# A change to a kernel

A Trainium2 kernel in raw Bass. Each change is traced through the code before it is run; then its result is given, and at the end why.

## The inputs

From the reference program:

~~~python
kernel_name = 'mk_perceiver_d1_seqx_r8_b6b185'
~~~

The reference program's inputs, by name, type and shape:

~~~text
x: float32 [16, 32, 512]
ctx_4096: float32 [16, 512, 512]
L0_xattn_W_lin1: float32 [64, 256]
L0_xattn_b_lin1: float32 [64]
L0_xattn_W_lin2: float32 [64, 256]
L0_xattn_b_lin2: float32 [64]
L0_xattn_W_conv1: float32 [32, 64]
L0_xattn_W_conv2: float32 [64, 64]
L0_xattn_W_conv3: float32 [32, 128]
L0_attn_norm_w: float32 [512]
L0_attn_in_proj_w: float32 [18560, 512]
L0_attn_conv_w: float32 [10240, 4]
L0_attn_conv_b: float32 [10240]
L0_attn_dt_bias: float32 [128]
L0_attn_A_log: float32 [128]
L0_attn_Dp: float32 [128]
L0_attn_gnorm_w: float32 [8192]
L0_attn_out_proj_w: float32 [512, 8192]
L0_ffn_w1q: float32 [1376, 128]
L0_ffn_a1: float32 [2, 512]
L0_ffn_b1: float32 [1376, 2]
L0_ffn_w3q: float32 [1376, 128]
L0_ffn_a3: float32 [2, 512]
L0_ffn_b3: float32 [1376, 2]
L0_ffn_w2q: float32 [512, 344]
L0_ffn_a2: float32 [2, 1376]
L0_ffn_b2: float32 [512, 2]
~~~

## The kernel

This version passes the check below. Parts that the changes do not touch are left out, as marked.

~~~python
from contextlib import ExitStack
import concourse.bass as bass
from concourse import mybir
F32 = mybir.dt.float32
F16 = mybir.dt.float16
BF16 = mybir.dt.bfloat16
I32 = mybir.dt.int32
ALU = mybir.AluOpType
ACT = mybir.ActivationFunctionType
X = mybir.AxisListType.X
B, S, D = 16, 32, 512
N = D
C = S
NT = N // 128
M = 4
K = 10
HALF = K // 2
BITS = 10
LEAD = HALF
PTS = 3
SUBS = 15
GROUPS = 12
GP = PTS * SUBS
PADN = GP * GROUPS
NSUB = (N - LEAD) // PTS + 2
GC = 32 * SUBS
RES = 3
RUNS = (0, 0, LEAD), (LEAD + 1, LEAD, N)
EXT = (LEAD + 1) * K + N + HALF - 1
# ... lines 30 to 33 left out
TOK = B * S
TT = TOK // 128
DT = D // 128
# ... lines 37 to 65 left out
def chain(eng, sem):
    count = [0]
    def link(ins):
        count[0] += 1
        ins.then_inc(sem, 1)
        eng.wait_ge(sem, count[0])
        return ins
    return link
def norm_and_keys(nc, io, scratch, mv_key, st_key, keys_in, weights, latn, fixed):
    with ExitStack() as ctx:
# ... lines 76 to 78 left out
        def sem(name):
            used.append(ctx.enter_context(nc.semaphore(name)))
            return used[-1]
# ... lines 82 to 94 left out
        P64 = B * N // 128
        A = sb("A", [128, 4, 3, P64], I32)
# ... lines 97 to 118 left out
        q_out = sem("q_out")
# ... lines 120 to 134 left out
        def load_keys(eng, m):
            for r in range(2):
                row = scratch["pk"][m, 2 * r:2 * r + 2, :].rearrange("(r h) (b n) -> r (h b) n", h=2, b=B)
                for tile, at in ((mv_key, 32 * m + r), (st_key, 32 * m + 2 + r)):
                    eng.dma_start(tile[at:at + 1, :, :, 0:N].rearrange("r h b n -> r (h b) n"), row).then_inc(keys_in, 16)
        @block.sync
        def _(sp):
# ... lines 142 to 149 left out
            sp.dma_start(scratch["q"], ci[:, :]).then_inc(q_out, 16)
            sp.wait_ge(q_out, 16)
# ... lines 152 to 199 left out
        def _(dve):
# ... lines 201 to 207 left out
            link(v.tensor_tensor(d, cmax, cmin, ALU.subtract))
# ... lines 209 to 211 left out
            for whole, high, low in ((d, dh, dl), (s, sh, sl)):
                link(v.tensor_scalar(high.bitcast(I32), whole.bitcast(I32), -4096, None, ALU.bitwise_and))
                link(v.tensor_tensor(low, whole, high, ALU.subtract))
            link(v.tensor_tensor(t0, sh, dh, ALU.mult))
            link(v.tensor_scalar(e, t0, -1.0, 1023.0, ALU.mult, ALU.add))
            for a, b in ((sh, dl), (sl, dh), (sl, dl)):
                link(v.tensor_tensor(t1, a, b, ALU.mult))
                link(v.tensor_tensor(e, e, t1, ALU.subtract))
            link(v.tensor_tensor(t1, e, r, ALU.mult))
            link(v.tensor_tensor(s, s, t1, ALU.add))
            link(v.tensor_scalar(cv[:, :], co[:, :], cmin, s, ALU.subtract, ALU.mult))
# ... lines 223 to 225 left out
            link(v.tensor_tensor(cf[:, :], cf[:, :], cg[:, :], ALU.subtract))
# ... lines 227 to 236 left out
            for t in range(4):
                last = v.tensor_scalar(latn[:, t, :], lat[:, t, :], mv[:, t, 0:1], rstd[:, t:t + 1],
                                       ALU.subtract, ALU.mult)
# ... lines 240 to 272 left out
            flat = A[:, :, :, :].rearrange("p m k i -> p (m k i)")
            flat2 = A2[:, :, :, :].rearrange("p m k i -> p (m k i)")
            for shift, mask in ((16, 0x030000FF), (8, 0x0300F00F), (4, 0x030C30C3), (2, 0x09249249)):
                link(v.scalar_tensor_tensor(flat2, flat, shift, flat, ALU.logical_shift_left, ALU.bitwise_or))
                link(v.tensor_scalar(flat, flat2, mask, None, ALU.bitwise_and))
# ... lines 278 to 289 left out
            for l, W in enumerate(weights):
# ... lines 291 to 299 left out
                link(v.tensor_tensor(copies[:, C:2 * C], both[:, l, :], coarse[:, l, :], ALU.subtract))
# ... lines 301 to 307 left out
def ranks(nc, io, scratch, rank, mv_key, st_key, keys_in):
    with ExitStack() as ctx:
# ... lines 310 to 312 left out
        def sem(name):
            used.append(ctx.enter_context(nc.semaphore(name)))
            return used[-1]
        sign = sb("sign", [128, 4, N], F16)
        less = sb("less", [128, 4, N], F16)
        tally = sb("tally", [128, 2, B, NT])
# ... lines 319 to 327 left out
        def _(pe):
# ... lines 329 to 331 left out
            for b in range(B):
# ... lines 333 to 345 left out
        def _(dve):
            v = nc.vector
            with dve.Fori(0, B) as b:
                for t in range(NT):
                    for m in (1, 3):
                        dve.wait_ge(compared, b * (M * NT) + (t * M + m + 1))
                        dve.wait_ge(counted, b * (2 * NT) + (2 * t + m // 2 + 1))
                        v.tensor_scalar(less[:, (2 * t + m // 2) % 4, :], diff[:, t % 2, m, :], 0.0, 0.0, ALU.is_lt,
                                        ALU.add, accum_out=rank[:, bass.ds(b + m * B, 1), t]).then_inc(counted, 1)
            dve.wait_ge(signed, B * 2 * NT + 4)
            v.tensor_scalar(rank[:, :, :].rearrange("p (a c) t -> p a c t", a=2)[:, :, 0:B, :], tally[:, :, :, :],
                            -0.5, (N - 1) / 2.0, ALU.mult, ALU.add).then_inc(scaled, 1)
        @block.scalar
        def _(act):
            with act.Fori(0, B) as b:
# ... lines 361 to 364 left out
                        nc.scalar.activation(sign[:, (2 * t + m // 2) % 4, :], diff[:, t % 2, m, :], ACT.Sign,
                                             accum_out=tally[:, m // 2, bass.ds(b, 1), t]).then_inc(signed, 1)
def inverse_root(v, link, out, var, root, tmp):
    link(v.reciprocal(out, root))
    link(v.tensor_tensor(tmp, out, out, ALU.mult))
    link(v.tensor_tensor(tmp, tmp, var, ALU.mult))
    link(v.tensor_scalar(tmp, tmp, -0.5, 1.5, ALU.mult, ALU.add))
    return link(v.tensor_tensor(out, out, tmp, ALU.mult))
def split16(v, link, high, low, whole):
    link(v.tensor_copy(high, whole))
    return link(v.tensor_tensor(low, whole, high, ALU.subtract))
def steps(eng, step, T, U):
    for s in list(range(U)):
        step(s % U, lambda lag, s=s: (s - lag, (s - lag) // U) if 0 <= s - lag < T else None)
    with eng.Fori(1, T // U) as i:
        for k in range(U):
            step(k, lambda lag, k=k: (i * U + (k - lag), i + (k - lag) // U))
    for s in range(T, T + U):
        step(s % U, lambda lag, s=s: (s - lag, (s - lag) // U) if 0 <= s - lag < T else None)
def gather_windows(nc, io, scratch, layer, O, feats, runs, perm, rank, fixed):
    with ExitStack() as ctx:
        def sb(name, shape, dt=F32):
            return ctx.enter_context(nc.sbuf_tensor(name + layer, shape, dt))
        used = []
        def sem(name):
            used.append(ctx.enter_context(nc.semaphore(name + "_gw" + layer)))
            return used[-1]
        H2 = EXT // 2
        ident, rep, place = (fixed[name] for name in ("ident", "rep", "place"))
        fb = sb("fb", [32, 2, N])
        t16 = sb("t16", [128, 2, NT * C], F16)
        l16 = sb("l16", [128, 2, NT * C], F16)
        onehot = sb("onehot", [128, 2, M * NT, EXT], F16)
        apart = sb("apart", [128, 3, EXT], F16)
        minus_rank = sb("minus_rank", [128, M * B, NT])
        unit = sb("unit_g", [128, 1])
        ext = sb("ext", [128, 4, EXT])
        cen = sb("cen", [128, 4, PADN])
        cen16 = sb("cen16", [128, 4, PADN], F16)
        QT = sb("QT", [128, 4, GROUPS, GC], F16)
        ptok = ctx.enter_context(nc.psum_tensor("ptok" + layer, [128, 2, 512], F32))
        pcen = ctx.enter_context(nc.psum_tensor("pcen" + layer, [128, 2, 512], F32))
        pext = ctx.enter_context(nc.psum_tensor("pext" + layer, [128, 2, 2, 512], F32))
        zeroed = sem("zeroed")
        f_in = [sem("f_in0"), sem("f_in1")]
        f_used = sem("f_used")
        tokens_out = sem("tokens_out")
        t16_ready = sem("t16_ready")
        l16_ready = sem("l16_ready")
        hot_ready = sem("hot_ready")
        rank_turned = sem("rank_turned")
        apart_ready = sem("apart_ready")
        late_hot = sem("late_hot")
        gathered = sem("gathered")
        ext_ready = sem("ext_ready")
        cen_ready = sem("cen_ready")
        q_v = sem("q_v")
        q_out = [sem(f"q_out{k}") for k in range(4)]
        QV = PTS + 1
        HOT = 10
        LATE = M * NT - HOT
        SL = 128 // O
        QO = 16 * (M + 2)
        ZEROS = 6
        ctx.callback(clear, nc, used)
        block = ctx.enter_context(nc.Block())
        def rows(tile, k, at, *dims):
            one = tile[:, k, at:at + 1]
# ... lines 433 to 438 stand in the diff
            c16 = scratch["c16"].rearrange("(m c) (s a x) -> m s c a x", m=2, s=SL, x=PADN)
            a = bass.ds(r * (4 // SL) + k // SL, 1)
            eng.dma_start(c16[m, k % SL][:, a, :].rearrange("c a x -> c (a x)"),
                          cen16[m * C:(m + 1) * C, k, :]).then_inc(q_out[k], 16)
        def store_windows(eng, k, r, m):
            q16 = scratch["q16"].rearrange("(c m) (e a g s x) -> m e s c a g x", m=M, e=SL // 2, g=GROUPS, s=2, x=GC)
            a = bass.ds(r * (4 // SL) + k // SL, 1)
            eng.dma_start(q16[m, k % SL // 2, k % 2][:, a, :, :].rearrange("c a g x -> c (a g) x"),
                          QT[m * C:(m + 1) * C, k, :, :]).then_inc(q_out[k], 16)
        @block.sync
        def _(sp):
            def step(k, at):
                if at(0):
                    b, i = at(0)
                    sp.wait_ge(f_used, b + 1)
                    for s0, n0, n1 in runs:
                        sp.dma_start(fb[:, k % 2, n0:n1], feats[k * C:(k + 1) * C, bass.ds(i, 1), s0:s0 + n1 - n0]
                                     .rearrange("c b n -> c (b n)")).then_inc(f_in[k % 2], 16)
                if at(2):
                    (b, r), k2 = at(2), (k - 2) % 4
                    sp.wait_ge(cen_ready, b + 3)
                    for m in range(2):
                        store_centre(sp, k2, r, m)
                if at(3):
                    (b, r), k3 = at(3), (k - 3) % 4
                    sp.wait_ge(q_v, b * QV + 5 * QV)
                    for m in range(M // 2 if late(b) else M):
                        store_windows(sp, k3, r, m)
            steps(sp, step, B, 4)
            for k in range(4):
                sp.wait_ge(q_out[k], QO * (B // 4) + QO)
        @block.gpsimd
        def _(pool):
            for tile in (cen, cen16):
                nc.gpsimd.memset(tile[:, :, LEAD:LEAD + 1], 0.0).then_inc(zeroed, 1)
                nc.gpsimd.memset(tile[:, :, N + 1:PADN], 0.0).then_inc(zeroed, 1)
            turns = QT[:, :, :, :].rearrange("p k g x -> p k (g x)").rearrange("p k (w x) -> p k w x", x=32 * RES)
            nc.gpsimd.memset(turns[:, :, :, PTS * K * RES:], 0.0).then_inc(zeroed, 1)
            nc.gpsimd.memset(turns[:, :, NSUB // RES:, 0:PTS * K * RES], 0.0).then_inc(zeroed, 1)
# ... lines 478 to 483 stand in the diff
            v.memset(unit[:, :], 1.0).then_inc(rank_turned, 1)
            v.tensor_scalar(minus_rank[:, :, :], rank[:, :, :], -1.0, None, ALU.mult).then_inc(rank_turned, 1)
            dve.sem_inc(l16_ready, 2)
            dve.sem_inc(q_v, 4 * QV)
            def step(k, at):
                if at(0):
                    (b, _), h = at(0), k % 2
                    dve.wait_ge(gathered, b + 1)
                    if not first(b):
                        dve.wait_ge(t16_ready, b + 1)
                        v.tensor_tensor(l16[:, h, :], ptok[:, h, 0:NT * C], t16[:, h, :],
                                        ALU.subtract).then_inc(l16_ready, 1)
                    for mt in range(HOT):
                        if first(b) and mt == HOT // 2:
                            dve.wait_ge(t16_ready, b + 1)
                            v.tensor_tensor(l16[:, h, :], ptok[:, h, 0:NT * C], t16[:, h, :],
                                            ALU.subtract).then_inc(l16_ready, 1)
                        v.tensor_scalar(onehot[:, h, mt, :], place[:, :],
                                        rank[:, bass.ds(b + perm[mt // NT] * B, 1), mt % NT], None,
                                        ALU.is_equal).then_inc(hot_ready, 1)
                if at(1):
                    (b, i), k = at(1), (k - 1) % 4
                    dve.wait_ge(zeroed, ZEROS)
                    dve.wait_ge(ext_ready, b + 3)
# ... lines 508 to 519 stand in the diff
                                    rows(cen, k, 0, (1, PTS), (0, K), (PTS, 2)), ALU.subtract).then_inc(q_v, 1)
            steps(dve, step, B, 4)
        @block.tensor
        def _(pe):
            pe.sem_inc(f_used, 2)
            pe.sem_inc(gathered, 2)
            def step(k, at):
                if at(0):
                    (b, i), h = at(0), k % 2
                    pe.wait_ge(f_in[h], (i * 32 + 16 * (k // 2 + 1)) * len(runs))
                    pe.wait_ge(l16_ready, b + 1)
                    pe.wait_ge(cen_ready, b + 1)
                    for t in range(NT):
                        last = nc.tensor.matmul(ptok[:, h, t * C:(t + 1) * C], fb[:, h, t * 128:(t + 1) * 128],
                                                ident[:, :], start=True, stop=True)
                    last.then_inc(tokens_out, 1)
                    nc.tensor.matmul(pcen[:, h, 0:N], rep[:, :], fb[:, h, :], start=True, stop=True).then_inc(f_used, 1)
                if at(1):
                    (b, _), k = at(1), (k - 1) % 4
                    h = k % 2
                    pe.wait_ge(l16_ready, b + 3)
                    pe.wait_ge(hot_ready, b * HOT + HOT)
                    pe.wait_ge(late_hot, b * LATE + LATE)
                    pe.wait_ge(ext_ready, b + 1)
                    for e in range(2):
                        for n in range(2 * NT):
                            half, t = (t16, l16)[n // NT], n % NT
                            for m in range(M):
                                last = nc.tensor.matmul(pext[m * C:(m + 1) * C, h, e, 0:H2],
                                                        half[:, h, t * C:(t + 1) * C],
                                                        onehot[:, h, m * NT + t, e * H2:(e + 1) * H2],
                                                        start=n == 0, stop=n == 2 * NT - 1)
                    last.then_inc(gathered, 1)
            steps(pe, step, B, 4)
        @block.scalar
        def _(act):
            act.sem_inc(cen_ready, 2)
            act.sem_inc(ext_ready, 2)
            act.wait_ge(zeroed, ZEROS)
            act.wait_ge(rank_turned, 2)
            def distance(b, j):
                mt = HOT + j
                nc.scalar.activation(apart[:, j % 3, :], place[:, :], ACT.Abs,
                                     bias=minus_rank[:, bass.ds(b + perm[mt // NT] * B, 1), mt % NT])\
                    .then_inc(apart_ready, 1)
            def hots(b, h, j0, j1):
                if j0 == 0:
                    distance(b, 0)
                for j in range(j0, j1):
                    if j + 1 < LATE:
                        act.wait_ge(late_hot, b * LATE + max(j - 1, 0))
                        distance(b, j + 1)
                    act.wait_ge(apart_ready, b * LATE + (j + 1))
                    nc.scalar.activation(onehot[:, h, HOT + j, :], apart[:, j % 3, :], ACT.Relu, scale=-1.0,
                                         bias=unit[:, :]).then_inc(late_hot, 1)
            def step(k, at):
                if at(0):
# ... lines 577 to 582 left out
                    nc.scalar.activation(t16[:, h, :], ptok[:, h, 0:NT * C], ACT.Copy).then_inc(t16_ready, 1)
# ... lines 584 to 586 left out
                if at(1):
                    (b, _), k1 = at(1), (k - 1) % 4
                    act.wait_ge(gathered, b + 3)
                    act.wait_ge(q_v, b * QV + QV)
                    nc.scalar.activation(ext[:, k1, :].rearrange("p (e x) -> p e x", e=2), pext[:, k1 % 2, :, 0:H2],
                                         ACT.Copy).then_inc(ext_ready, 1)
                if at(0):
# ... lines 594 to 596 left out
                    act.wait_ge(q_out[k], i * QO + QO)
                    act.wait_ge(q_v, b * QV + QV)
                    for s0, n0, n1 in RUNS:
                        nc.scalar.activation(cen16[:, k, s0:s0 + n1 - n0], pcen[:, h, n0:n1], ACT.Copy)
                        last = nc.scalar.activation(cen[:, k, s0:s0 + n1 - n0], pcen[:, h, n0:n1], ACT.Copy)
                    last.then_inc(cen_ready, 1)
                if at(3) and late(at(3)[0]):
                    (b, r), k3 = at(3), (k - 3) % 4
                    act.wait_ge(q_v, b * QV + 5 * QV)
                    for m in range(M // 2, M):
                        store_windows(act, k3, r, m)
            steps(act, step, B, 4)
def window_attention(nc, io, scratch, layer, O, W, hmax, stat):
    T = B * GROUPS
# ... lines 611 to 616 left out
    BW = 32 * SEG
    PB = 512 // BW
    NBK = -(-SUBS // PB)
    with ExitStack() as ctx:
# ... lines 621 to 625 left out
        def sem(name):
            used.append(ctx.enter_context(nc.semaphore(name + "_wa" + layer)))
            return used[-1]
        maskL = sb("maskL", [128, 128], F16)
        maskR = sb("maskR", [128, GC], F16)
        QX = sb("QX", [128, NQ, SUBS // RES, 4, 32 * RES], F16)
# ... lines 632 to 639 left out
        A = sb("Ap", [128, ND, GC])
        AT = sb("AT", [128, NA, GC])
        Vs = sb("Vs", [128, RV, SUBS * O])
        Hs = sb("Hs", [128, 2, SUBS * PTS * K])
        junk = sb("junk", [128, 2, SUBS * PTS * K])
# ... lines 645 to 672 left out
        def blocks(p, at, width):
            flat = pQ[:, p, :, 0:PB * BW].rearrange("p c (s x) -> p c s x", x=BW)[:, :, :, at:at + width]
            if PB * BW < 512 or SUBS % PB == 0:
                return flat
# ... lines 677 to 681 left out
        def wide(k, c):
            return QM[:, k, c, :].rearrange("p (w x r) -> p w x r", x=32, r=RES)
        def column(c):
            return W["neigh_hi"][:, 32 * c - 32:32 * c].unsqueeze(1).unsqueeze(3).to_broadcast([128, SUBS // RES, 32, RES])
        def valid(tile):
            return tile.rearrange("p (s x) -> p s x", x=32)[:, :, 0:PTS * K]
        @block.sync
        def _(sp):
            q16 = scratch["q16"].rearrange("p (e q s x) -> p e q s x", e=SL // 2, s=2, x=GC)
            c16 = scratch["c16"].rearrange("p (s q x) -> p s q x", s=SL, x=GP)
            def step(k, at):
                if at(0) and k % 2 == 0:
# ... lines 694 to 699 left out
                    for h in range(4):
                        sp.dma_start(QX[32 * h:32 * h + 32, kq:kq + 2, :, h, :].rearrange("p g w x -> p (g w) x"),
                                     src[32 * h:32 * h + 32, :, :].rearrange("p g (w x) -> p (g w) x", w=SUBS // RES))\
                            .then_inc(q_in[kq // 2], 16)
                if at(4) and k % 2 == 0:
                    (t, r), k = at(4), (k - 4) % U
                    if isinstance(t, int) and t == 0:
# ... lines 707 to 713 left out
        def _(pe):
# ... lines 715 to 717 left out
            def scores(k, at):
                if at(0):
                    t, r = at(0)
                    p, kq = k % 2, k % NQ
                    if isinstance(t, int) and t < NQ:
                        pe.wait_ge(wide_ready if t < NQ // 2 else wide_late, (t % (NQ // 2) + 1) * (SEG - 1))
                    qx = [QX[:, kq, u // RES, :, :].rearrange("p h (x r) -> p (h x) r", r=RES)[:, :, u % RES] for u in range(SUBS)]
                    qm = [QM[:, kq, :, :].rearrange("p c (w x r) -> p c w x r", x=32, r=RES)[:, :, u // RES, :, u % RES]
# ... lines 726 to 741 left out
            def mix(k, at):
                if at(5) and (k - 5) % SL == SL - 1:
# ... lines 744 to 750 left out
                    for slot, half in strips:
                        at0 = slot * O + 32 * half
                        out = pH[at0:at0 + 32, p, 0:GC].rearrange("p (s x) -> p s x", x=32)[:, :, 0:PTS * K]\
                            .rearrange("p s (n j) -> p s n j", n=PTS)
                        ctr = CT[:, first + slot, :].rearrange("p (s n) -> p s n", n=PTS).unsqueeze(3)\
                            .to_broadcast([128, SUBS, PTS, K])
# ... lines 757 to 759 left out
                    for u in range(SUBS):
                        for slot, half in strips:
                            at0 = slot * O + 32 * half
                            last = nc.tensor.matmul(pH[at0:at0 + 32, p, 32 * u:32 * u + PTS * K],
                                                    Vs[:, first + slot, u * O + 32 * half:u * O + 32 * half + 32],
                                                    AT[:, (first + slot) % NA, 32 * u:32 * u + PTS * K],
# ... lines 766 to 772 left out
        def _(dve):
# ... lines 774 to 783 left out
            def step(k, at):
# ... lines 785 to 802 left out
                if at(6) and (k - 6) % SL == SL - 1:
# ... lines 804 to 807 left out
                    v.tensor_reduce(hmax[:, bass.ds(q * GP, GP)],
                                    Hs[:, p, :].rearrange("p (n j) -> p n j", j=K), X, ALU.max).then_inc(hmax_done, 1)
            steps(dve, step, T, U)
        @block.gpsimd
        def _(pool):
# ... lines 813 to 820 left out
            def step(k, at):
                if at(1):
# ... lines 823 to 825 left out
                    nc.gpsimd.tensor_tensor(valid(Dm[:, p, :]), valid(Sc[:, p, :]),
                                            mx[:, p, :].unsqueeze(2).to_broadcast([128, SUBS, PTS * K]),
                                            ALU.subtract).then_inc(shifted, 1)
                if at(3):
# ... lines 830 to 832 left out
                    nc.gpsimd.tensor_tensor(valid(A[:, p, :]), valid(E[:, p, :]),
                                            R[:, p, :].unsqueeze(2).to_broadcast([128, SUBS, PTS * K]),
# ... lines 835 to 837 left out
        def _(act):
            act.dma_start(maskL[:, :], io["maskL"]).then_inc(const_in, 16)
            act.dma_start(maskR[:, :], io["maskR"]).then_inc(const_in, 16)
            for k in range(NQ // 2, NQ):
                for c in range(1, SEG):
                    nc.scalar.activation(wide(k, c), column(c), ACT.Copy).then_inc(wide_late, 1)
# ... lines 844 to 848 left out
            def step(k, at):
                if at(1):
# ... lines 851 to 853 left out
                    nc.scalar.activation(like(Sc[:, (k - 1) % ND, :], 32, PTS * K), blocks(p, 0, PTS * K), ACT.Copy)\
                        .then_inc(scores_out, 1)
                if at(1):
# ... lines 857 to 859 left out
                    nc.scalar.activation(like(Vs[:, kv % RV, :], O, O), blocks(p, 32, O), ACT.Copy).then_inc(vs_ready, 1)
                if at(6) and (k - 6) % SL == SL - 1:
                    (t, r), k6 = at(6), (k - 6) % U
                    q, p = pack(r, k6), k6 // SL % 2
                    rows = pH[:, p, 0:GC].rearrange("p (s x) -> p s x", x=32)[:, :, 0:PTS * K]
                    act.wait_ge(mixed, q + 1 + RV // SL)
                    act.wait_ge(hmax_done, q + 1)
                    nc.scalar.activation(Hs[:, p, :].rearrange("p (s x) -> p s x", x=PTS * K), rows, ACT.Copy,
# ... lines 868 to 881 left out
def instance_scales(v, link, dve, A, W, stat, part, mean, var, root, scale, shift, tmp, var_ready, root_ready):
    amax, bias = W["amax"][:, :], W["bias"][:, :]
    link(v.tensor_reduce(part[:, :, :], stat[:, :, :].rearrange("p a (b g) -> p a b g", g=GROUPS), X, ALU.add))
    link(v.tensor_scalar(part[:, :, :], part[:, :, :], 1.0 / (N * K), None, ALU.mult))
    link(v.tensor_tensor(tmp[:, :], part[:, 0, :], part[:, 0, :], ALU.mult))
    link(v.tensor_tensor(var[:, :], part[:, 1, :], tmp[:, :], ALU.subtract))
# ... lines 888 to 895 left out
def instance_norm(nc, io, scratch, layer, O, W, hmax, stat, w, latn):
    A = B * O // 128
    with ExitStack() as ctx:
# ... lines 899 to 901 left out
        def sem(name):
            used.append(ctx.enter_context(nc.semaphore(name + "_in" + layer)))
            return used[-1]
# ... lines 905 to 937 left out
        def _(act):
# ... lines 939 to 945 left out
            for q in range(TT):
                act.wait_ge(joined, q + 1)
                nc.scalar.activation(latn[:, q, :], ph[:, q, :], ACT.Copy).then_inc(kept, 1)
# ... lines 949 to 965 left out
def join_features(nc, io, w, kept, f2, W, stat, x1, row):
    A = B * 2 * C // 128
# ... lines 968 to 972 left out
        def sem(name):
            used.append(ctx.enter_context(nc.semaphore(name)))
            return used[-1]
# ... lines 976 to 1090 left out
def cross_attention(nc, io, scratch, x1, row):
    with ExitStack() as ctx:
        def sb(name, shape, dt=F32):
            return ctx.enter_context(nc.sbuf_tensor(name, shape, dt))
        rank = sb("rank", [128, M * B, NT])
# ... lines 1096 to 1105 left out
        with ExitStack() as kctx:
            mv_key, st_key = (kctx.enter_context(nc.sbuf_tensor(n, [128, 2, B, N + 2], F16)) for n in ("mv_key", "st_key"))
# ... lines 1108 to 1119 left out
def row_norm(nc, v, link, act_sqrt, src, dst, st, mv, tmp):
# ... lines 1121 to 1126 left out
    for t in range(TT):
        link(v.tensor_scalar(dst[:, t, :], src[:, t, :], mv[:, t, 0:1], rstd[:, t:t + 1],
                             ALU.subtract, ALU.mult))
def mamba_prepare(nc, io, scratch, P):
    NB = 2 * GR
    LATE = TAPS - 1
    with ExitStack() as ctx:
# ... lines 1134 to 1136 left out
        def sem(name):
            used.append(ctx.enter_context(nc.semaphore(name)))
            return used[-1]
# ... lines 1140 to 1142 left out
        x1 = P["acc"]
        xin = sb("xin", [128, TT, D])
        hn = sb("hn", [128, TT, D])
        row = P["row"]
        nw = sb("nw", [128, DT])
        wdt = sb("wdt", [128, DT, 128])
# ... lines 1149 to 1154 left out
        W = sb("W_s", [128, 4, DT, 128])
        W16 = sb("W16_s", [128, 4, 2, DT, 128], F16)
        taps = sb("taps_s", [128, NB * 5])
        cv = sb("cv_s", [128, 2, B, S])
# ... lines 1159 to 1167 left out
        hT_ready = sem("hT_ready")
        h_high = sem("h_high")
# ... lines 1170 to 1176 left out
        ln_ready = sem("ln_ready")
        dta_ready = sem("dta_ready")
        dta_turned = sem("dta_turned")
        parts_ready = sem("parts_ready")
        seg_ready = sem("seg_ready")
        decay_ready = sem("decay_ready")
        w_high = sem("w_high_s")
        w_split = sem("w_split_s")
        projected = sem("projected_s")
        tapped = sem("tapped_s")
        conved = sem("conved_s")
        silued = sem("silued_s")
        cb_ready = sem("cb_ready")
        cb_masked = sem("cb_masked")
        v_chain = sem("v_chain_p")
        ctx.callback(clear, nc, used)
        block = ctx.enter_context(nc.Block())
        def channel(t):
            return t // 2 + GR * (t % 2)
        @block.sync
        def _(sp):
            def weights(t):
                sp.dma_start(W[:, t % 4, :, :], io["in_proj"][2 * CT_ + channel(t)]).then_inc(t_in[t % 4], 16)
            sp.dma_start(ident[:, :], io["ident"]).then_inc(i_in, 16)
            for dst, src in ((nw[:, :], io["norm_w"]), (P["conv"][:, :], io["conv"]),
                             (wdt[:, :, :], io["in_proj"][2 * CT_ + 2 * GR]), (hp[:, :], io["head_par"])):
                sp.dma_start(dst, src).then_inc(w_in, 16)
            for t in range(4):
                weights(t)
            sp.dma_start(causal[:, :], io["causal"]).then_inc(l_in, 16)
            sp.dma_start(later[:, :, :], io["later"].bitcast(BF16)).then_inc(l_in, 16)
            for t in range(4, NB):
                sp.wait_ge(w_split, t - 3)
                weights(t)
        @block.scalar
        def _(act):
            def high(t):
                act.wait_ge(t_in[t % 4], 16 * (t // 4 + 1))
                if t >= 4:
                    act.wait_ge(projected, t - 3)
                nc.scalar.activation(W16[:, t % 4, 0, :, :], W[:, t % 4, :, :], ACT.Copy, scale=2.0 ** 10)\
                    .then_inc(w_high, 1)
            def tap(t):
                act.wait_ge(projected, t + 1)
                if t >= 2:
                    act.wait_ge(silued, t - 1)
                c = channel(t) * 5
                nc.scalar.activation(cv[:, t % 2, :, :].rearrange("p b s -> p (b s)"), pr[:, t % 4, :], ACT.Identity,
                                     scale=taps[:, c + LATE:c + TAPS],
                                     bias=P["conv"][:, CT_ * 5 + c + TAPS:CT_ * 5 + c + TAPS + 1]).then_inc(tapped, 1)
            def silu(t):
                act.wait_ge(conved, LATE * (t + 1))
                if t >= 4:
# ... lines 1230 to 1242 stand in the diff
            nc.scalar.activation(sp_[:, 2, :], sp_[:, 1, :], ACT.Exp, scale=-1.0).then_inc(exp_ready, 1)
            act.wait_ge(taps_ready, 1)
            tap(0)
            act.wait_ge(one_ready, 1)
            nc.scalar.activation(sp_[:, 4, :], sp_[:, 3, :], ACT.Ln).then_inc(ln_ready, 1)
            high(4)
            for t in range(NB):
                if t + 1 < NB:
                    tap(t + 1)
                if t + 5 < NB:
                    high(t + 5)
                silu(t)
            for i in range(0, S, 2):
                act.wait_ge(seg_ready, i + 2)
                nc.scalar.activation(P["decay"][:, :, :, i:i + 2].rearrange("p q h i -> p i (q h)"),
                                     pr[:, i % 4:i % 4 + 2, :], ACT.Exp).then_inc(decay_ready, 2)
        @block.vector
        def _(dve):
            v = nc.vector
            link = chain(dve, v_chain)
            def low(t):
                dve.wait_ge(w_high, t + 1)
                v.scalar_tensor_tensor(W16[:, t % 4, 1, :, :], W[:, t % 4, :, :], 2.0 ** 10, W16[:, t % 4, 0, :, :],
                                       ALU.mult, ALU.subtract).then_inc(w_split, 1)
            def conv(t):
                dve.wait_ge(tapped, t + 1)
                raw = pr[:, t % 4, :].rearrange("p (b s) -> p b s", b=B)
                c = channel(t) * 5 + LATE
                for d in range(1, TAPS):
                    if d > 1:
                        dve.wait_ge(conved, t * LATE + d - 1)
                    late = cv[:, t % 2, :, d:]
                    v.scalar_tensor_tensor(late, raw[:, :, 0:S - d], taps[:, c - d:c - d + 1], late,
                                           ALU.mult, ALU.add).then_inc(conved, 1)
            def mask(g):
                dve.wait_ge(l_in, 32)
                dve.wait_ge(cb_ready, g + 1)
                v.tensor_tensor(P["cb"][:, g, :, :], pt[:, 2 + g % 2, :].rearrange("p (q i) -> p q i", q=TT),
                                causal[:, :].unsqueeze(1).to_broadcast([128, TT, 128]), ALU.mult)\
                    .then_inc(cb_masked, 1)
            for t in range(TT):
                last = v.tensor_scalar(hn[:, t, :], x1[:, t, :], row[:, 0, t:t + 1], row[:, 2, t:t + 1],
                                       ALU.subtract, ALU.mult)
            last.then_inc(hn_ready, 1)
            dve.wait_ge(w_in, 16 * 4)
            v.tensor_scalar(taps[:, :], P["conv"][:, CT_ * 5:], 2.0 ** -10, None, ALU.mult).then_inc(taps_ready, 1)
            for d in range(DT):
                dve.wait_ge(turned, d + 1)
                v.tensor_scalar(P["hT"][:, d, :], pt[:, d, :], nw[:, d:d + 1], None, ALU.mult).then_inc(hT_ready, 1)
            for d in range(DT):
                dve.wait_ge(h_high, d + 1)
                v.tensor_tensor(P["h16"][:, 1, d, :], P["hT"][:, d, :], P["h16"][:, 0, d, :],
                                ALU.subtract).then_inc(h_split, 1)
# ... lines 1296 to 1305 left out
            for t in range(TT):
                link(v.tensor_scalar(xin[:, t, :], x1[:, t, :], row[:, 0, t:t + 1], row[:, 1, t:t + 1],
                                     ALU.subtract, ALU.mult))
# ... lines 1309 to 1319 left out
            for t in range(2, NB):
# ... lines 1321 to 1331 left out
                if t == 9:
                    dve.wait_ge(dta_turned, 1)
                    link(v.tensor_copy(P["dt"][:, :, :].rearrange("p q h -> p (q h)"), pt[:, 0, :]))
                    link(v.tensor_copy(parts[:, 0, :], pt[:, 1, :]))
                    link(v.tensor_tensor(rest[:, 0, :], pt[:, 1, :], parts[:, 0, :], ALU.subtract))
                if t == 11:
                    link(v.tensor_copy(parts[:, 1, :], rest[:, 0, :]))
                    link(v.tensor_tensor(rest[:, 1, :], rest[:, 0, :], parts[:, 1, :], ALU.subtract))
# ... lines 1340 to 1346 left out
        def _(pe):
# ... lines 1348 to 1358 left out
            for d in range(DT):
# ... lines 1360 to 1364 left out
            for d in range(DT):
                pe.wait_ge(hT_ready, d + 1)
                last = nc.tensor.matmul(pr[:, 3, :], wdt[:, d, :], P["hT"][:, d, :], start=d == 0, stop=d == DT - 1)
            last.then_inc(dt_raw, 1)
            for t in range(NB):
                if t == 0:
                    pe.wait_ge(h_split, DT)
# ... lines 1372 to 1376 left out
                for d in range(DT):
                    for a, b in ((0, 0), (0, 1), (1, 0)):
                        last = nc.tensor.matmul(pr[:, t % 4, :], W16[:, t % 4, a, d, :], P["h16"][:, b, d, :],
                                                start=d + a + b == 0, stop=d == DT - 1 and a == 1)
# ... lines 1381 to 1402 left out
def mamba_mix(nc, io, scratch, P):
    T, U = CT_, TPG
    LATE = TAPS - 1
    with ExitStack() as ctx:
# ... lines 1407 to 1411 left out
        def sem(name):
            used.append(ctx.enter_context(nc.semaphore(name)))
            return used[-1]
# ... lines 1415 to 1418 left out
        Wg = sb("Wg", [128, 2, DT, 128])
        Wh = sb("Wh", [128, 2, DT, 128])
        W16 = sb("W16", [128, 2, 4, 2, DT, 128], F16)
        h16 = P["h16"]
        Wo = sb("Wo", [128, 2, D])
        taps = sb("taps_m", [128, CT_ * 5])
        cv = sb("cv_m", [128, 2, B, S])
# ... lines 1426 to 1481 left out
        def _(sp):
            def step(k, at):
                if at(0):
                    t, r = at(0)
                    if isinstance(t, int) and t == 1:
# ... lines 1487 to 1500 left out
        def _(pe):
# ... lines 1502 to 1505 left out
            def project(out, i, quarter):
                for d in range(DT):
                    for a, b in ((0, 0), (0, 1), (1, 0)):
                        last = nc.tensor.matmul(out, W16[:, i, quarter, a, d, :], h16[:, b, d, :],
                                                start=d + a + b == 0, stop=d == DT - 1 and a == 1)
                return last
            def step(k, at):
# ... lines 1513 to 1536 left out
                if at(1):
                    (t, r), k1 = at(1), (k - 1) % U
                    if isinstance(t, int) and t == 0:
# ... lines 1540 to 1542 left out
                    if k1 == 2 and not (isinstance(r, int) and r == 0):
# ... lines 1544 to 1566 left out
        def _(act):
# ... lines 1568 to 1571 left out
            def step(k, at):
                if at(0):
                    t, r = at(0)
                    if isinstance(t, int) and t == 0:
# ... lines 1576 to 1579 left out
                if at(3):
# ... lines 1581 to 1583 left out
                    nc.scalar.activation(Wo16[:, k3 % 2, 0, :], Wo[:, k3 % 2, :], ACT.Copy,
                                         scale=2.0 ** 10).then_inc(wo_high, 1)
                    act.wait_ge(yg_ready, t + 5)
                    nc.scalar.activation(yw[:, k3 % 2, 0, :], yg[:, k3 % 2, :], ACT.Copy,
# ... lines 1588 to 1594 left out
                if at(0):
# ... lines 1596 to 1598 left out
                    nc.scalar.activation(cv[:, k % 2, :, :].rearrange("p b s -> p (b s)"), pX[:, :], ACT.Identity,
                                         scale=taps[:, bass.ds(t * 5 + TAPS - 1, 1)],
                                         bias=P["conv"][:, bass.ds(t * 5 + TAPS, 1)]).then_inc(tapped, 1)
# ... lines 1602 to 1605 left out
            def split_step(k, at):
                if at(0):
                    t, r = at(0)
                    for i, raw, raw_in, used_mm in ((0, Wg, g_in, gate_mm), (1, Wh, h_in, hid_mm)):
                        act.wait_ge(raw_in[k % 2], loads(k, r))
                        act.wait_ge(used_mm, t + 1)
                        nc.scalar.activation(W16[:, i, k % 4, 0, :, :], raw[:, k % 2, :, :], ACT.Copy,
# ... lines 1613 to 1616 left out
        def _(dve):
            v = nc.vector
            v.tensor_scalar(taps[:, :], P["conv"][:, 0:CT_ * 5], 2.0 ** -10, None, ALU.mult).then_inc(zeroed, 1)
# ... lines 1620 to 1630 left out
            def step(k, at):
# ... lines 1632 to 1642 left out
                if at(4) and (k - 4) % U == U - 1:
# ... lines 1644 to 1663 left out
                    for q in range(TT):
                        v.scalar_tensor_tensor(P["acc"][:, q, :], pO[:, q, :], rms[:, 2, q:q + 1], P["acc"][:, q, :],
                                               ALU.mult, ALU.add).then_inc(folded, 1)
                if at(1):
# ... lines 1668 to 1670 left out
                    v.tensor_tensor(hc[:, k1 % 2, :, :, :],
                                    pT[:, :].rearrange("p (q h x) -> p q h x", q=TT, h=2),
                                    P["dt"][:, :, bass.ds(t * 2, 2)].unsqueeze(3).to_broadcast([128, TT, 2, HD]),
                                    ALU.mult).then_inc(hc_ready, 1)
                if at(3):
                    (t, r), k3 = at(3), (k - 3) % U
                    dve.wait_ge(yw_high, t + 3)
                    v.scalar_tensor_tensor(yw[:, k3 % 2, 1, :], yg[:, k3 % 2, :], chan[:, 1, bass.ds(t, 1)],
                                           yw[:, k3 % 2, 0, :], ALU.mult, ALU.subtract).then_inc(yw_ready, 1)
                    dve.wait_ge(wo_high, t + 1)
                    v.scalar_tensor_tensor(Wo16[:, k3 % 2, 1, :], Wo[:, k3 % 2, :], 2.0 ** 10,
                                           Wo16[:, k3 % 2, 0, :], ALU.mult, ALU.subtract).then_inc(wo_split, 1)
                if at(0):
                    t, r = at(0)
                    dve.wait_ge(tapped, t + 1)
                    raw = pX[:, :].rearrange("p (b s) -> p b s", b=B)
# ... lines 1687 to 1692 left out
            def split_step(k, at):
                if at(1):
                    (t, _), k1 = at(1), (k - 1) % U
                    if isinstance(t, int) and t == 1:
# ... lines 1697 to 1699 left out
                    for i, raw in ((0, Wg), (1, Wh)):
                        dve.wait_ge(w_high, t * 2 + i + 1)
                        v.scalar_tensor_tensor(W16[:, i, k1 % 4, 1, :, :], raw[:, k1 % 2, :, :], 2.0 ** 10,
                                               W16[:, i, k1 % 4, 0, :, :], ALU.mult, ALU.subtract).then_inc(w_split, 1)
# ... lines 1704 to 1706 left out
        def _(pool):
# ... lines 1708 to 1710 left out
            def step(k, at):
                if at(1):
                    (t, r), k1 = at(1), (k - 1) % U
                    pool.wait_ge(mixed, t + 1)
                    for h in range(2):
                        nc.gpsimd.tensor_tensor(
                            MT[:, k1 % 2, h, :, :].rearrange("p q (b i) -> p q b i", b=4),
                            P["cb"][:, bass.ds(r, 1), :, :].rearrange("p g q (b i) -> p (g q) b i", b=4),
                            P["decay"][:, :, bass.ds(t * 2 + h, 1), :].to_broadcast([128, TT, 4, S]),
                            ALU.mult).then_inc(mt_ready, 1)
                if at(3):
                    (t, r), k3 = at(3), (k - 3) % U
                    pool.wait_ge(sq_ready, t + 3)
                    if k3 == 0:
                        if not (isinstance(r, int) and r == 0):
# ... lines 1726 to 1733 left out
def feed_forward(nc, io, scratch, P, out):
    with ExitStack() as ctx:
# ... lines 1736 to 1738 left out
        def sem(name):
            used.append(ctx.enter_context(nc.semaphore(name)))
            return used[-1]
        HT = 4 * FR
        LR = 38
# ... lines 1744 to 1749 left out
        a13 = sb("a13", [128, DT, LR])
# ... lines 1751 to 1753 left out
        rows = sb("rows_f", [LR, 4])
# ... lines 1755 to 1757 left out
        x2 = P["acc"]
# ... lines 1759 to 1762 left out
        xT = sb("xT_f", [128, DT, TOK])
# ... lines 1764 to 1821 left out
        def _(sp):
# ... lines 1823 to 1826 left out
            sp.dma_start(rows[:, :], io["rows"]).then_inc(b_in, 16)
# ... lines 1828 to 1837 left out
        def _(act):
# ... lines 1839 to 1841 left out
            nc.scalar.activation(W16[:, 0, 0, :], w13[:, 0, :], ACT.Copy, scale=UP).then_inc(w_high, 1)
            nc.scalar.activation(W16[:, 1, 0, :], w13[:, 1, :], ACT.Copy, scale=UP).then_inc(w_high, 1)
            act.wait_ge(b_in, 32)
            nc.scalar.activation(bh[:, :], b13[:, :], ACT.Copy, scale=UP).then_inc(b_high, 1)
            act.wait_ge(xf_ready, 1)
            nc.scalar.activation(X16[:, 0, :], xf[:, :], ACT.Copy).then_inc(x_high, 1)
            act.wait_ge(w2_in, 48)
            nc.scalar.activation(A2[:, :, 0:2], a2[:, :, :], ACT.Copy, scale=UP).then_inc(w2_high, 1)
            nc.scalar.activation(W2[:, 0, :, :], w2[:, :, :], ACT.Copy, scale=UP).then_inc(w2_high, 1)
            for n in range(HT):
# ... lines 1852 to 1858 left out
                nc.scalar.activation(u16[:, n % 2, 0, :], u_of(n), ACT.Copy).then_inc(u_high, 1)
                if n % 4 == 3 and n >= 4:
                    act.wait_ge(uf_ready, 3 * (n // 4))
                    nc.scalar.activation(uf16[:, 0, n // 4 - 1, :], uf[:, n // 4 - 1, :], ACT.Copy).then_inc(uf_high, 1)
            act.wait_ge(uf_ready, 3 * FR)
            nc.scalar.activation(uf16[:, 0, FR - 1, :], uf[:, FR - 1, :], ACT.Copy).then_inc(uf_high, 1)
        @block.vector
        def _(dve):
# ... lines 1867 to 1873 left out
            for d in range(DT):
                dve.wait_ge(turned, d + 1)
                v.tensor_copy(xT[:, d, :], turned_to(d)).then_inc(xT_ready, 1)
                if d:
                    dve.wait_ge(xT_ready, d + 1)
                    last = v.tensor_tensor(xf[:, :], xT[:, 0, :] if d == 1 else xf[:, :], xT[:, d, :], ALU.add)
                    if d < DT - 1:
                        link(last)
            last.then_inc(xf_ready, 1)
            def low(i):
                dve.wait_ge(w_high, i + 1)
                v.scalar_tensor_tensor(W16[:, i, 1, :], w13[:, i, :], UP, W16[:, i, 0, :],
                                       ALU.mult, ALU.subtract).then_inc(w_split, 1)
            low(0)
            dve.wait_ge(x_high, 1)
            v.tensor_tensor(X16[:, 1, :], xf[:, :], X16[:, 0, :], ALU.subtract).then_inc(x_split, 1)
# ... lines 1890 to 1893 left out
            link(v.tensor_scalar(lh[:, 1, :], L16[:, :], rows[:, 1:2], None, ALU.mult))
            v.scalar_tensor_tensor(L16[:, :], lh[:, 0, :], rows[:, 0:1], lh[:, 1, :], ALU.mult, ALU.add)\
                .then_inc(la_ready, 1)
            dve.wait_ge(b_high, 1)
            link(v.tensor_scalar(bh[:, :], bh[:, :], rows[:, 3:4], None, ALU.mult))
            v.scalar_tensor_tensor(B16[:, :], b13[:, :], rows[:, 2:3], bh[:, :], ALU.mult, ALU.add).then_inc(b_split, 1)
            dve.wait_ge(w2_high, 2)
            v.scalar_tensor_tensor(A2[:, :, 2:4], a2[:, :, :], UP, A2[:, :, 0:2], ALU.mult, ALU.subtract)\
                .then_inc(a2_split, 1)
            for n in range(HT):
# ... lines 1904 to 1913 left out
                v.tensor_tensor(u16[:, n % 2, 1, :], u_of(n), u16[:, n % 2, 0, :], ALU.subtract).then_inc(u_split, 1)
                if n == 5:
                    v.scalar_tensor_tensor(W2[:, 1, :, :], w2[:, :, :], UP, W2[:, 0, :, :], ALU.mult, ALU.subtract)\
                        .then_inc(w2_split, 1)
                if n % 4 == 3 and n >= 4:
                    r = n // 4 - 1
                    dve.wait_ge(uf_high, r + 1)
                    v.tensor_tensor(uf16[:, 1, r, :], uf[:, r, :], uf16[:, 0, r, :], ALU.subtract).then_inc(uf_split, 1)
            dve.wait_ge(uf_high, FR)
            v.tensor_tensor(uf16[:, 1, FR - 1, :], uf[:, FR - 1, :], uf16[:, 0, FR - 1, :], ALU.subtract)\
# ... lines 1924 to 1943 left out
        def _(pe):
            pe.wait_ge(i_in, 16)
            pe.wait_ge(xn_ready, 1)
            for d in range(DT):
# ... lines 1948 to 1952 left out
            pe.wait_ge(xT_ready, DT)
            for d in range(DT):
                last = nc.tensor.matmul(pl[0:LR, :], a13[:, d, :], xT[:, d, :], start=d == 0, stop=d == DT - 1)
# ... lines 1956 to 2001 left out
def program(nc, io, scratch, out):
    with ExitStack() as ctx:
        def sb(name, shape):
            return ctx.enter_context(nc.sbuf_tensor(name, shape, F32))
        P = {"acc": sb("acc", [128, TT, D]), "row": sb("row", [128, 3, TT])}
        cross_attention(nc, io, scratch, P["acc"], P["row"])
        with ExitStack() as mctx:
            def msb(name, shape, dt=F32):
                return mctx.enter_context(nc.sbuf_tensor(name, shape, dt))
            P["hT"] = msb("hT", [128, DT, TOK])
            P["h16"] = msb("h16", [128, 2, DT, TOK], F16)
            P["dt"] = msb("dt_tok", [128, TT, HEADS])
            P["decay"] = msb("decay", [128, TT, HEADS, S])
            P["cb"] = msb("cb", [128, GR, TT, 128])
            P["conv"] = msb("conv", [128, (CT_ + 2 * GR) * 5])
            mamba_prepare(nc, io, scratch, P)
            mamba_mix(nc, io, scratch, P)
        feed_forward(nc, io, scratch, P, out)
def constants():
    import numpy as np
    c = {}
    c["idx"] = ((np.arange(B * N) % N).reshape(128, -1) / 512.0).astype(np.float16)
    unit = np.repeat(np.array([32.0, 2.0 ** -10], np.float16), B)[None, None, :, None]
# ... lines 2025 to 2028 left out
    lead = np.where(e < LEAD * K, np.minimum(e % K, e // K + LEAD), -1)
    place = np.where(e < (LEAD + 1) * K, lead, np.minimum(e - (LEAD + 1) * K, N - 1))
# ... lines 2031 to 2040 left out
    c["rows"] = np.stack([mid, 1 - 2.0 * mid, 1024.0 * low, 1 - 2.0 * low], 1).astype(np.float32)
    c["maskL"] = np.array([[1024.0 * (i % 32 // K == n) * (n < PTS) for i in range(128)] for n in range(128)], np.float16)
    c["maskR"] = np.tile(np.array([-1024.0 * (x // K != n) * (n < PTS) for n in range(128)], np.float16), (1, SUBS))
    return c
def kernel(**inputs):
# ... lines 2046 to 2050 left out
    arrays = {
        "x": a["x"].reshape(B * S, D),
        "coords": a["ctx_4096"][:, :3, :].transpose(1, 0, 2).reshape(3 * B, N),
# ... lines 2054 to 2068 left out
    arrays["in_proj"] = w.reshape(-1, 128, DT, 128).transpose(0, 3, 2, 1)
    arrays["out_proj"] = a["L0_attn_out_proj_w"].T.reshape(CT_, 128, D)
    arrays["norm_w"] = a["L0_attn_norm_w"].reshape(DT, 128).T
# ... lines 2072 to 2084 left out
    arrays["a13"] = np.concatenate([a["L0_ffn_a1"]] * 3 + [gap] + [a["L0_ffn_a3"]] * 3)\
        .reshape(38, DT, 128).transpose(2, 1, 0)
# ... lines 2087 to 2094 left out
    out = nc.dram_tensor("out_0_dram", (B, S, D), F32, kind="ExternalOutput").ap()
    def dram(name, shape, dt=F32):
        return nc.dram_tensor("scratch_" + name, shape, dt).ap()
    scratch = {"q": dram("q", (48, N), I32), "f0": dram("f0", (B * C, N)),
               "pk": dram("pk", (M, 4, B * N), F16)}
    scratch.update({"q16": dram("q16", (128, B * GROUPS * GC), F16),
                    "c16": dram("c16", (2 * C, B * PADN), F16),
                    "f1": dram("f1", (128, B // 4, PADN))})
# ... lines 2103 to 2105 left out
~~~

## The check

Each version is built for the chip and then run in the instruction-level simulator with its race detector on. The run must end, and the outputs must be finite and agree with the reference within bounds. A version can fail by a data race, a semaphore race, a deadlock, NaN or inf, wrong values, a read of memory that it has not written, or a refusal by the build. The simulator fills memory that was never written with NaN and refuses most reads of bytes that still belong to an earlier tile.

## Change 1, to the kernel above

~~~diff
--- before.py
+++ after.py
@@ -433,6 +433,15 @@
             return bass.AP(one.tensor, one.offset, [one.ap[0]] + [list(d) for d in dims])
         def first(b):
             return isinstance(b, int) and b == 0
+        def final(b):
+            return isinstance(b, int) and b == B - 1
+        def differ(eng, k, n):
+            flat = QT[:, k, :, :].rearrange("p g x -> p (g x)").rearrange("p (w x r) -> p w x r", x=32, r=RES)
+            W3 = NSUB // RES
+            eng.tensor_tensor(flat[:, 0:W3, n * K:(n + 1) * K, :],
+                              rows(ext, k, LEAD * K + HALF - 1 + n, (PTS * RES, W3), (1, K), (PTS, RES)),
+                              rows(cen, k, n, (PTS * RES, W3), (0, K), (PTS, RES)),
+                              ALU.subtract).then_inc(q_v, 1)
         def late(b):
             return isinstance(b, int) and b >= B - 2
         def store_centre(eng, k, r, m):
@@ -478,6 +487,10 @@
             pool.wait_ge(zeroed, ZEROS)
             for k in range(4):
                 pool.sem_inc(q_out[k], QO)
+            pool.wait_ge(ext_ready, B + 2)
+            pool.wait_ge(cen_ready, B + 2)
+            pool.wait_ge(q_out[(B - 1) % 4], (B // 4) * QO)
+            differ(nc.gpsimd, (B - 1) % 4, PTS - 1)
         @block.vector
         def _(dve):
             v = nc.vector
@@ -508,12 +521,8 @@
                     dve.wait_ge(cen_ready, b + 3)
                     dve.wait_ge(q_out[k], i * QO + QO)
                     flat = QT[:, k, :, :].rearrange("p g x -> p (g x)").rearrange("p (w x r) -> p w x r", x=32, r=RES)
-                    W3 = NSUB // RES
-                    for n in range(PTS):
-                        v.tensor_tensor(flat[:, 0:W3, n * K:(n + 1) * K, :],
-                                        rows(ext, k, LEAD * K + HALF - 1 + n, (PTS * RES, W3), (1, K), (PTS, RES)),
-                                        rows(cen, k, n, (PTS * RES, W3), (0, K), (PTS, RES)),
-                                        ALU.subtract).then_inc(q_v, 1)
+                    for n in range(PTS - 1 if final(b) else PTS):
+                        differ(v, k, n)
                     dve.wait_ge(q_v, b * QV + 5 * QV - 1)
                     v.tensor_tensor(flat[:, 0, 0:PTS * K, 0:2].rearrange("p (n j) r -> p n j r", n=PTS),
                                     rows(ext, k, 0, (K, PTS), (1, K), (K * PTS, 2)),
@@ -1230,13 +1239,13 @@
                     act.wait_ge(cb_ready, t // 2 - 1)
                 nc.scalar.activation(BC[:, t % 4, :], cv[:, t % 2, :, :].rearrange("p b s -> p (b s)"), ACT.Silu)\
                     .then_inc(silued, 1)
+            for d in range(DT):
+                act.wait_ge(hT_ready, d + 1)
+                nc.scalar.activation(P["h16"][:, 0, d, :], P["hT"][:, d, :], ACT.Copy).then_inc(h_high, 1)
             high(0)
             high(1)
             act.wait_ge(w_in, 16 * 4)
             nc.scalar.activation(aneg[:, :], hp[:, 1:2], ACT.Exp)
-            for d in range(DT):
-                act.wait_ge(hT_ready, d + 1)
-                nc.scalar.activation(P["h16"][:, 0, d, :], P["hT"][:, d, :], ACT.Copy).then_inc(h_high, 1)
             high(2)
             high(3)
             act.wait_ge(z_ready, 1)
~~~

### Trace

1. Hunks in diff order.
 - `final(b)` is new and true only for the Python int 15.
 - `differ(eng, k, n)` holds the old window subtraction: it reads `ext` and `cen`, writes `QT`, and adds 1 to `q_v`.
 - The Pool block gains three waits (`ext_ready`, `cen_ready`, `q_out[3]`) and `differ(nc.gpsimd, 3, 2)`.
 - The DVE loop runs n = 0, 1 for the final b and n = 0, 1, 2 otherwise.
 - In `mamba_prepare`, Activation's `h16` copies move ahead of `high(0)` and `high(1)`.

2. Where does `final(b)` fire? `steps(dve, step, B, 4)` has T=16, U=4. The Fori covers s = 4..15, where lag 1 yields register values for b = 3..14, so `final` is False. At s=16 the closure gives (15, 3) as ints, so `final` is True with k = (0-1)%4 = 3. That matches Pool's `(B - 1) % 4` = 3, so exactly one subtraction moves, in exactly one trip.

3. Is the new Pool operand legal? All three operands are SBUF tiles: `ext` F32, `cen` F32 and `QT` F16. No PSUM is touched. Each pattern has the partition plus three free dims (57, 10, 3), with NSUB = 171 and W3 = 57. The output count is 1710 and both inputs count 1710. The last `ext` index is 5*10+5-1+2 + 56*9 + 9 + 6 = 575, and EXT = 576. The last `cen` index is 2+504+6 = 512, inside PADN = 540. The shapes and bounds hold.

4. Do Pool's waits cover its inputs? `act.sem_inc(ext_ready, 2)` plus one per b makes 18 mean that b=15's `ext` is written, and `pool.wait_ge(ext_ready, B + 2)` is 18. `cen_ready` also starts at 2 and gains one per b, so 18 is b=15 again. QO = 96. `q_out[3]` starts at 96 and gains 96 for each of b = 3, 7, 11, giving 384 = `(B // 4) * QO`. The stores from slot 3 have therefore finished before Pool rewrites it. Reads and reuse are ordered.

5. Does the lead overwrite follow Pool's write? At b=15 DVE waits for `b * QV + 5 * QV - 1` = 79. Earlier increments total 16 + 15*4 = 76. Two from DVE and one from Pool make 79, so all three subtractions must land before the overlapping write to `flat[:, 0, 0:PTS * K, 0:2]`. SP's wait for 80 then includes the lead. The final trip's own counts close.

6. Can Pool's increment arrive before the final trip, while an earlier trip is still counting `q_v`? Its two triggers decide this.
 - `ext_ready` = 18 is Activation's copy for b=15, in its step 16. That copy waits for `gathered` 18 and for `q_v` 15*4+4 = 64, a value that stands for trips through b=11.
 - `gathered` 18 is PE's trip b=15. It waits for `l16_ready` 18, `hot_ready` 160, `late_hot` and `ext_ready` 16.
 - DVE makes `hot_ready` 160 in step s=15, inside `if at(0)`. The `if at(1)` part of that same step, the b=14 windows, comes afterwards on DVE's queue.
 
 This chain therefore orders Pool after DVE's b=15 one-hots, and so after issue of the b=13 windows, but not after the b=14 windows.

7. Is there another ordering edge? `cen_ready` 18 comes from Activation's step 15, whose printed waits right before the `cen` copies are `q_out[3]` 384 and `q_v` 64; `q_out[3]` speaks of b=11. Activation's wait for b=14's windows, in `if at(3) and late(...)`, is the value 76 in step 17, after the step-16 copy that releases Pool. PE never waits on `q_v`. Lines 577-582, 584-586 and 594-596 are left out, and nothing is assumed of them. In the printed lines nothing puts Pool's increment after DVE's b=14 increments.

8. What does that do to b=14? Before it, `q_v` is 16 + 14*4 = 72. DVE issues n = 0, 1, 2 and waits for 75. The intended set is three DVE increments. With Pool's increment early, 72 + 2 + 1 = 75 is also met while n=2 on slot 2 is unfinished. The lead write overlaps that subtraction at w=0, columns 20..29, r = 0, 1.

 SP's wait for b=14's stores is 14*4+20 = 76. It can be met by 72 + 3 + 1, with the lead write not finished and `QT` slot 2 already being stored. Both waits can be met by different sets of increments.

9. Does likely timing hide this? After the b=15 one-hots, PE runs 2*8*4 = 64 matmuls of 288 columns, Activation copies `ext`, and Pool then runs 1710 two-input elements. DVE's b=14 work is three passes of 1710 elements plus the lead. By the Trainium skill's GPSIMD page, a two-input Pool pass costs about 2.6 cycles per element, so Pool's increment probably lands last and values would come out right. That is a matter of duration, not of a wait. Engines have separate instruction streams and meet only through semaphores, as the Trainium skill's architecture page states. A race detector need not see the bad interleaving to object.

10. Does the `mamba_prepare` move deadlock? Activation now first waits for `hT_ready` d+1. DVE produces that after `hn_ready`, `w_in` 64 and `turned`, none of which needs `w_high` in the printed lines. DVE then waits for `h_high`, which Activation now supplies earlier. `high(0)` and `high(1)` need only `t_in`. SP's `w_split` waits begin at t=4, after the loads for 0..3 and both `l_in` DMAs are issued. The PE lines at 1348-1358 are left out. No cycle appears.

11. Does the move disturb data? `P["h16"][:, 0, d, :]` keeps the same writer and the same `hT_ready` wait, and DVE's subtraction keeps its `h_high` wait. `aneg` still follows `w_in` 64. This hunk is only a reorder.

12. Weighing. Operands, bounds, the b=15 totals and the reorder all hold. The fault is the second incrementer of `q_v`: Pool's single increment is unordered with DVE's b=14 waits and with SP's wait for 76, and either threshold can be met by the wrong mixture. The values probably survive in simulated time, so wrong numbers rank below. The forecast is a semaphore race report on `q_v`; a pass remains possible if the detector judges only the executed order.

Verdict before the run: it fails with a semaphore race (chance of passing: 30 in 100).

### Result

The version failed with a semaphore race.

~~~text
SemaphoreRace: Pool (I-1956) increments semaphore 137:q_v_gw1 from 76 to 77 and is not ordered after DVE (I-2424)'s wait for it >= 75, which can be met by DVE (I-2418) (incremented it to 73), DVE (I-2419) (incremented it to 74), DVE (I-2420) (incremented it to 75) and also by DVE (I-2418) (incremented it to 73), DVE (I-2419) (incremented it to 74) and this update: on hardware the wait may pass after either.
~~~

## Trying a fix

Steps 6 to 8 found this fault. I-1956 is the Pool `differ`; I-2418 to I-2420 are DVE's three b=14 subtractions, 72 to 75, and I-2424's wait for 75 is theirs. Pool needs its own semaphore, and final `q_v` thresholds must be one lower.

~~~diff
--- before.py
+++ after.py
@@ -420,4 +420,5 @@
         cen_ready = sem("cen_ready")
         q_v = sem("q_v")
+        q_p = sem("q_p")
         q_out = [sem(f"q_out{k}") for k in range(4)]
         QV = PTS + 1
@@ -436,5 +437,5 @@
         def final(b):
             return isinstance(b, int) and b == B - 1
-        def differ(eng, k, n):
+        def differ(eng, k, n, done):
             flat = QT[:, k, :, :].rearrange("p g x -> p (g x)").rearrange("p (w x r) -> p w x r", x=32, r=RES)
             W3 = NSUB // RES
@@ -442,5 +443,5 @@
                               rows(ext, k, LEAD * K + HALF - 1 + n, (PTS * RES, W3), (1, K), (PTS, RES)),
                               rows(cen, k, n, (PTS * RES, W3), (0, K), (PTS, RES)),
-                              ALU.subtract).then_inc(q_v, 1)
+                              ALU.subtract).then_inc(done, 1)
         def late(b):
             return isinstance(b, int) and b >= B - 2
@@ -471,5 +472,5 @@
                 if at(3):
                     (b, r), k3 = at(3), (k - 3) % 4
-                    sp.wait_ge(q_v, b * QV + 5 * QV)
+                    sp.wait_ge(q_v, b * QV + (5 * QV - final(b)))
                     for m in range(M // 2 if late(b) else M):
                         store_windows(sp, k3, r, m)
@@ -491,5 +492,5 @@
             pool.wait_ge(cen_ready, B + 2)
             pool.wait_ge(q_out[(B - 1) % 4], (B // 4) * QO)
-            differ(nc.gpsimd, (B - 1) % 4, PTS - 1)
+            differ(nc.gpsimd, (B - 1) % 4, PTS - 1, q_p)
         @block.vector
         def _(dve):
@@ -523,6 +524,8 @@
                     flat = QT[:, k, :, :].rearrange("p g x -> p (g x)").rearrange("p (w x r) -> p w x r", x=32, r=RES)
                     for n in range(PTS - 1 if final(b) else PTS):
-                        differ(v, k, n)
-                    dve.wait_ge(q_v, b * QV + 5 * QV - 1)
+                        differ(v, k, n, q_v)
+                    dve.wait_ge(q_v, b * QV + (5 * QV - 1 - final(b)))
+                    if final(b):
+                        dve.wait_ge(q_p, 1)
                     v.tensor_tensor(flat[:, 0, 0:PTS * K, 0:2].rearrange("p (n j) r -> p n j r", n=PTS),
                                     rows(ext, k, 0, (K, PTS), (1, K), (K * PTS, 2)),
@@ -612,5 +615,5 @@
                 if at(3) and late(at(3)[0]):
                     (b, r), k3 = at(3), (k - 3) % 4
-                    act.wait_ge(q_v, b * QV + 5 * QV)
+                    act.wait_ge(q_v, b * QV + (5 * QV - final(b)))
                     for m in range(M // 2, M):
                         store_windows(act, k3, r, m)
~~~

After its initial `sem_inc`, only DVE's subtractions raise `q_v`, in queue order. At b=15 it goes 76, 78 and, with the lead, 79; the lead waits for 78 and `q_p` 1, the stores for 79, so Pool's write reaches them through DVE. Pool's `q_out[3]` wait for 384 is safe, since b=15's stores follow Activation's wait for the same count. The risks are one more semaphore and a left-out wait on `q_v` 80, which is unlikely. Chance of passing: 85 in 100.

The patched version passed the check.

The pass confirms the separate semaphore and lowered final counts in the simulator; the patched version was not run on a chip. The patch cures the fault: Pool keeps the moved subtraction and no overlap is given up. "final `q_v` thresholds must be one lower" is too strong: DVE could supply the missing increment after waiting for Pool and its own two. "Pool needs its own semaphore" is too strong as well: a Pool wait for `q_v` 76 before its subtraction would order its increment after all of b=14's, at the price of the overlap with them. The forecast guessed at left-out lines about a wait for 80. The `mamba_prepare` hunk was not tested alone.

## Why change 1 failed

The message reports Pool's increment as unordered with DVE's b=14 wait for 75. The rule behind it: an increment that could help meet a wait, uncounted by it, has to be ordered after that wait or after the increments it counted. Before the change only DVE raised `q_v`, in its queue order.

On a chip the engines meet only through semaphores (the skill's architecture page), so the mixture is possible. Likely durations put Pool last, so harm is unclear (not run).

The trace in hindsight. The forecast was right, by the real cause. Steps 6 and 8 decided it, and both hold.

The result settles step 9's timing doubt for the simulator: Pool's increment came after all of b=14's, and the report came anyway. Step 8's second threshold, SP's 76, is not named by the message; the patched version lacks that mixture too, since Pool no longer touches `q_v`. Steps 7 and 10 set aside left-out lines; the message bears out step 7, and the patched version keeps step 10's reorder and passes. Step 9's durations were an estimate.

To carry over. When one instruction of a counted group moves to another engine but still increments the group's semaphore, check every earlier wait on it, not only the last trip's total: for each wait that does not count the newcomer but that it could help to meet, its increment must be ordered after that wait, or after the increments which that wait counted.
